# A change to a kernel

A Trainium2 kernel in raw Bass. Each change is traced through the code before it is run; then its result is given, and at the end why.

## The inputs

From the reference program:

~~~python
kernel_name = 'mk_adj_resnorm_d1_adj_256_0024ed'
_drawn_inputs = setup_inputs
def setup_inputs(seed: int = 0):
    np.random.seed(seed)
    _w = jnp.asarray
    def _rec_inputs():
        import jax
        import jax.numpy as jnp
        _gk = jax.random.key(seed)
        x = -0.0002144 + 1 * jax.random.normal(jax.random.fold_in(_gk, 1), (16, 1024, 256), jnp.float32)
        _a = jax.random.bernoulli(jax.random.fold_in(_gk, 2), 0.03125, (16, 1024, 1024))
        _a = jnp.logical_or(_a, jnp.swapaxes(_a, -1, -2))
        _a = jnp.logical_or(_a, jnp.eye(1024, dtype=bool))
        adj = _a.astype(jnp.int32)
        return x, adj
    x, adj = _rec_inputs()
    def _L0_gnn_setup():
        import jax, jax.numpy as jnp
        import numpy as np
        B, N, D, T = (512, 50, 256, 64)
        NEG = -9000000000000000.0
        LRELU_SLOPE = 0.2
        key = jax.random.key(seed)
        k0, k1, k2, k3, k4 = jax.random.split(key, 5)
        hidden = jax.random.normal(k0, (B, N, D), dtype=jnp.float32)
        adj = jax.random.randint(k1, (B, N, N), 0, 6, dtype=jnp.int32)
        A_interval = jax.random.uniform(k2, (B, N, N), dtype=jnp.float32)
        stdv = 1.0 / np.sqrt(D)
        a_rel = jax.random.uniform(k3, (5, D), dtype=jnp.float32, minval=-stdv, maxval=stdv)
        t_rel = jax.random.uniform(k4, (5, T), dtype=jnp.float32, minval=-stdv, maxval=stdv)
        time_w = jnp.asarray(1.0 / 10.0 ** np.linspace(0, 9, T, dtype=np.float32))
        return {'hidden': hidden, 'adj': adj, 'A_interval': A_interval, 'a_rel': a_rel, 't_rel': t_rel, 'time_w': time_w}
    _L0_gnn_all = _L0_gnn_setup()
    _L0_gnn_in = {k: v for k, v in _L0_gnn_all.items() if k in ('a_rel', 't_rel', 'time_w', )}
    del _L0_gnn_all
    return {
        "x": x,
        "adj": adj,
        "L0_gnn_a_rel": _L0_gnn_in["a_rel"],
        "L0_gnn_t_rel": _L0_gnn_in["t_rel"],
        "L0_gnn_time_w": _L0_gnn_in["time_w"],
    }
def setup_inputs(seed=0):
    import zlib
    import numpy as np
    out = dict(_drawn_inputs(seed))
    spreads = {}
    factors = {'L0_gnn_t_rel': 4.969, 'L0_gnn_time_w': 8.0}
    for name, (base, spread) in spreads.items():
        noise = np.random.default_rng([zlib.crc32(name.encode()), seed]).standard_normal(out[name].shape)
        drawn = base * np.exp(spread * noise) if base else spread * noise
        out[name] = jnp.asarray(drawn.astype(out[name].dtype))
    for name, factor in factors.items():
        out[name] = (out[name] * factor).astype(out[name].dtype)
    return out
~~~

## The kernel

This version passes the check below. Parts that the changes do not touch are left out, as marked.

~~~python
import math
from contextlib import ExitStack
import concourse.bass as bass
from concourse import mybir
ALU = mybir.AluOpType
ACT = mybir.ActivationFunctionType
AX_X = mybir.AxisListType.X
F32 = mybir.dt.float32
F32R = mybir.dt.float32r
BF16 = mybir.dt.bfloat16
I32 = mybir.dt.int32
P = 128
BANK = 512
NEG = -9.0e15
SLOPE = 0.2
EPS = 1e-5
MASKED = 2.0 ** 80
SUSPECT = 2.0 ** 78
ROUND = 1.5 * 2.0 ** 23
TWO_PI_HI = 6.28125
TWO_PI_MID = float.fromhex("0x1.fb4p-10")
TWO_PI_LO = 2.0 * math.pi - TWO_PI_HI - TWO_PI_MID
RSQRT_MAGIC = float(0x5F3759DF)
NEWTON_STEPS = 3
NEWTON_OPS = 3 + 3 * NEWTON_STEPS
SETS = [
    [[(1, 0, 2), (0, 0, 1)], [(2, 0, 3)]],
    [[(3, 0, 4)]],
    [[(4, 0, 3)]],
    [[(4, 3, 2)], [(5, 0, 3)]],
    [[(5, 3, 3)], [(6, 0, 4)]],
    [[(6, 4, 3)]],
    [[(7, 0, 4)]],
    [[(7, 4, 4)]],
]
GROUPS = sum(len(s) for s in SETS)
GROUPS_BEFORE = [sum(len(s) for s in SETS[:k]) for k in range(len(SETS))]
GROUPS_TO_ROW = [max(n + 1 for n, g in enumerate(sum(SETS, [])) if any(r == row for r, _, _ in g)) for row in range(8)]
ADJ_SLOTS = 4
PREP = 12
SCORES = 9
PAIR = 16
def triangle(row):
    return (2, 0)[row] if row < 2 else row * (row + 1) // 2
def relation_attention(nc: bass.Bass, x: bass.AP, adj: bass.AP, a_rel: bass.AP, t_rel: bass.AP, time_w: bass.AP,
                       out: bass.AP):
    B, N, D = x.shape
    R, T = t_rel.shape
    TILES = N // P
    ALL = B * TILES
    DC = D // P
    HALVES = N // BANK
    PER = BANK // P
    BLOCKS = triangle(TILES)
    assert TILES == len(SETS) and PAIR == 2 * TILES and ALL % PAIR == 0
    with ExitStack() as ctx:
        def sb(name, shape, dt=F32):
            return ctx.enter_context(nc.sbuf_tensor(name, shape, dt))
        def psum(name, shape):
            return ctx.enter_context(nc.psum_tensor(name, shape, F32))
        def sem(name):
            return ctx.enter_context(nc.semaphore(name))
# ... lines 63 to 71 left out
        x_rows = sb("x_rows", [P, PAIR, D])
# ... lines 73 to 84 left out
        pT_hi = sb("pT_hi", [P, 2, TILES, P], F32R)
        pT_lo = sb("pT_lo", [P, 2, TILES, P], F32R)
        y = sb("y", [P, 2, TILES, D])
        lows = sb("lows", [P, PAIR, 2])
        low = sb("low", [P, PAIR])
        sums = sb("sums", [P, PAIR])
        inv = sb("inv", [P, PAIR])
        stats = sb("stats", [P, PAIR, 6])
        moments = sb("moments", [P, 2, TILES, 2])
        rstd = sb("rstd", [P, 2, TILES])
        shift = sb("shift", [P, 2, TILES])
        newton = sb("newton", [P, TILES])
        extremes = sb("extremes", [P, 2, TILES])
# ... lines 98 to 101 left out
        ps_pT = psum("ps_pT", [P, TILES, P])
        ps_o = psum("ps_o", [P, D])
# ... lines 104 to 126 left out
        out_stored = [sem(f"out_stored_{k}") for k in range(2)]
# ... lines 128 to 141 left out
        low_ready = sem("low_ready")
        probs_ready = sem("probs_ready")
        pT_ready = sem("pT_ready")
        pT_hi_ready = sem("pT_hi_ready")
        pT_lo_ready = sem("pT_lo_ready")
        o_ready = sem("o_ready")
        inv_ready = sem("inv_ready")
        y_ready = sem("y_ready")
        stats_ready = sem("stats_ready")
        moments_ready = sem("moments_ready")
        extremes_step = sem("extremes_step")
        norm_step = sem("norm_step")
        norm_ready = sem("norm_ready")
# ... lines 155 to 181 left out
        g_rstd_step = sem("g_rstd_step")
# ... lines 183 to 186 left out
        def until(engine, semaphore, count, loop, per_pair):
            if loop is not None:
                engine.wait_ge(semaphore, loop * per_pair + count)
            elif count > 0:
                engine.wait_ge(semaphore, count)
        def until_all(engine, loop, *needs):
            if loop is None:
                for semaphore, count, per_pair in needs:
                    until(engine, semaphore, count, loop, per_pair)
                return
            values = [engine.to_reg(loop * per_pair + count) for _, count, per_pair in needs]
            engine.wait_ge(ident_ready, 1)
            for (semaphore, _, _), value in zip(needs, values):
                engine.wait_ge(semaphore, value)
        def steps(engine, step, first, last):
            for q in range(first, PAIR):
                step(q, None)
            with engine.Fori(1, ALL // PAIR - 1) as pair:
                for q in range(PAIR):
                    step(q, pair)
            for q in range(ALL - PAIR, last):
                step(q, None)
        def present(index, loop):
            return loop is not None or 0 <= index < ALL
        block = ctx.enter_context(nc.Block())
        @block.sync
        def _(sp):
            def at(index, loop, size):
                return bass.ds(loop * PAIR + index, size) if loop is not None else slice(index, index + size)
            def load_params():
                with nc.allow_non_contiguous_dma(reason="a few hundred words of parameters, once"):
                    for k in range(DC):
                        sp.dma_start(a_cols[:, k, :], a_rel[:, k * P:(k + 1) * P].rearrange("r d -> d r")).then_inc(params_loaded, 16)
                    sp.dma_start(t_cols[:], t_rel.rearrange("r t -> t r")).then_inc(params_loaded, 16)
                    sp.dma_start(w_col[:], time_w.rearrange("(t a) -> t a", a=1)).then_inc(params_loaded, 16)
            def step(q, loop):
                g = q + PREP + 2
                if g % 2 == 0 and present(g, loop):
                    until(sp, y_ready, g + 2 - PAIR, loop, PAIR)
                    sp.dma_start(x_rows[:, g % PAIR:g % PAIR + 2, :], x_blocks[:, at(g, loop, 2), :]).then_inc(x_loaded[g % PAIR // 2], 16)
                j = q + 5
                if present(j, loop):
                    until(sp, mask_ready, j - ADJ_SLOTS + 1, loop, PAIR)
                    sp.dma_start(adj_rows[:, j % ADJ_SLOTS, :], adj_tiles[:, at(j, loop, 1), :].rearrange("p a j -> p (a j)")).then_inc(adj_loaded[j % ADJ_SLOTS], 16)
                if q % TILES == 6 and present(q - TILES, loop):
                    done = q - 6 - TILES
                    until(sp, applied, done + TILES, loop, PAIR)
                    sp.dma_start(out_blocks[:, at(done, loop, TILES), :], y[:, done // TILES % 2, :, :]).then_inc(out_stored[done // TILES % 2], 16)
            def general():
                with sp.Fori(0, B) as b:
                    sp.dma_start(g_x, x_blocks[:, bass.ds(b * TILES, TILES), :]).then_inc(g_x_loaded, 16)
                    with sp.Fori(0, TILES) as t:
                        sp.dma_start(g_adj, adj_tiles[:, bass.ds(b * TILES + t, 1), :].rearrange("p a j -> p (a j)")).then_inc(g_adj_loaded, 16)
                        sp.wait_ge(g_normed, b * TILES + t + 1)
                        sp.dma_start(out_blocks[:, bass.ds(b * TILES + t, 1), :].rearrange("p a d -> p (a d)"), g_out).then_inc(g_stored, 16)
                sp.wait_ge(g_stored, 16 * ALL)
            for q in range(-PREP - 2, -PREP):
                step(q, None)
            load_params()
            steps(sp, step, -PREP, ALL + TILES - 1)
            for stored in out_stored:
                sp.wait_ge(stored, 8 * B)
            sp.wait_ge(flag_ready, 1)
            with sp.If(sp.value_load(flag[0:1, 0:1]) != 0):
                general()
        @block.gpsimd
        def _(pool):
            pool.memset(ident[:], 0.0).then_inc(ident_zero, 1)
            pool.wait_ge(ident_zero, 1)
            pool.affine_select(out=ident[:], in_=ident[:], compare_op=ALU.not_equal, fill=1.0, base=0,
                               pattern=[[-1, P]], channel_multiplier=1).then_inc(ident_ready, 1)
            def make_mask(j, loop):
                until_all(pool, loop, (adj_loaded[j % ADJ_SLOTS], 16 * (j // ADJ_SLOTS + 1), 16 * PAIR // ADJ_SLOTS), (low_ready, j - 1, PAIR))
                pool.tensor_scalar(mask[:, j % 2, :], adj_rows[:, j % ADJ_SLOTS, :], -1.0, -MASKED, ALU.add, ALU.mult).then_inc(mask_ready, 1)
            def split_x(g, loop):
                half, c = g // TILES % 2, g % TILES
                until_all(pool, loop, (x_loaded[g % PAIR // 2], 16 * (g // PAIR + 1), 16),
                          (o_ready, (g // TILES - 1) * TILES, PAIR))
                pool.tensor_scalar(x_hi[:, half, c, :], x_rows[:, g % PAIR, :], 1.0, 1.0, ALU.mult, ALU.mult).then_inc(x_hi_ready, 1)
                until(pool, x_hi_ready, g + 1, loop, PAIR)
                pool.tensor_tensor(x_lo[:, half, c, :], x_rows[:, g % PAIR, :], x_hi[:, half, c, :].bitcast(F32),
                                   ALU.subtract).then_inc(x_lo_ready, 1)
            def split_ax(g, loop):
                until(pool, ax_hi_ready, g + 1, loop, PAIR)
                pool.tensor_tensor(ax_lo[:, g % TILES, :, :], ax[:, g % 2, :, :], ax_hi[:, g % TILES, :, :].bitcast(F32),
                                   ALU.subtract).then_inc(ax_lo_ready, 1)
            def apply_norm(g, loop):
                half, c = g // TILES % 2, g % TILES
                until_all(pool, loop, (norm_ready, g // TILES + 1, 2))
                pool.tensor_scalar(y[:, half, c, :], y[:, half, c, :], rstd[:, half, c:c + 1], shift[:, half, c:c + 1],
                                   ALU.mult, ALU.add).then_inc(applied, 1)
            def step(q, loop):
                if present(q + 2, loop):
                    make_mask(q + 2, loop)
                if present(q + PREP, loop):
                    split_ax(q + PREP, loop)
                if present(q + TILES, loop):
                    split_x(q + TILES, loop)
                if 1 <= q % TILES <= 4:
                    for g in range(2):
                        g += q - q % TILES - TILES + 2 * (q % TILES - 1)
                        if present(g, loop):
                            apply_norm(g, loop)
            steps(pool, step, -PREP, ALL + TILES - 1)
        @block.scalar
        def _(act):
            act.wait_ge(angles_ready, 1)
            act.activation(phase[:, 1, :], phase[:, 0, :], ACT.Sin).then_inc(cosines_ready, 1)
            def copy_pT(q, loop):
                for h in range(HALVES):
                    until(act, pT_ready, 2 * q + h + 1, loop, 2 * PAIR)
                    if h == 0:
                        until(act, o_ready, q - 1, loop, PAIR)
                    act.activation(pT_hi[:, q % 2, h * PER:(h + 1) * PER, :], ps_pT[:, h * PER:(h + 1) * PER, :],
                                   ACT.Copy).then_inc(pT_hi_ready, 1)
            def slopes(s, loop):
                for k, group in enumerate(SETS[s % TILES]):
# ... lines 304 to 307 left out
                    act.activation(slope[:, n % 2, 0:width], ps_scores[:, n % 2, 0:width], ACT.Identity,
                                   bias=neg_c[:, 1:2], scale=SLOPE).then_inc(slope_ready, 1)
            def copy_xT(g, loop):
                until(act, xT_ready, g + 1, loop, PAIR)
                until(act, group_multiplied, (g // TILES - 1) * GROUPS, loop, 2 * GROUPS)
                c = g % TILES * P
                act.activation(xT_hi[:, g // TILES % 2, :, c:c + P], ps_x[:], ACT.Copy).then_inc(xT_hi_ready, 1)
            def exponentials(q, loop):
                until(act, low_ready, q + 1, loop, PAIR)
                act.activation(probs[:, q % 2, :], probs[:, q % 2, :], ACT.Exp, bias=low[:, q % PAIR:q % PAIR + 1],
                               scale=-1.0, accum_out=sums[:, q % PAIR:q % PAIR + 1]).then_inc(probs_ready, 1)
            def copy_ax(g, loop):
                until(act, ax_ready, g + 1, loop, PAIR)
                until(act, group_multiplied, (g // TILES - 1) * GROUPS + GROUPS_TO_ROW[g % TILES], loop, 2 * GROUPS)
                act.activation(ax_hi[:, g % TILES, :, :], ax[:, g % 2, :, :], ACT.Copy).then_inc(ax_hi_ready, 1)
            def step(q, loop):
                if present(q, loop):
                    copy_pT(q, loop)
                if present(q + PREP, loop):
                    copy_xT(q + PREP, loop)
                if present(q + 1, loop):
                    exponentials(q + 1, loop)
                if present(q + PREP, loop):
                    copy_ax(q + PREP, loop)
                if q == -SCORES:
                    act.wait_ge(c_ready, 3)
                if present(q + SCORES, loop):
                    slopes(q + SCORES, loop)
            def general():
                with act.Fori(0, B) as b:
                    for k in range(DC):
                        for h in range(HALVES):
                            act.wait_ge(g_xT_ready, b * (DC * HALVES) + (k * HALVES + h + 1))
                            act.activation(g_xT[:, k, h * BANK:(h + 1) * BANK],
                                           ps_pT[:, h * PER:(h + 1) * PER, :].rearrange("p c i -> p (c i)"),
                                           ACT.Copy).then_inc(g_xT_copied, 1)
                    with act.Fori(0, TILES) as t:
                        g = b * TILES + t
                        for r in range(R):
                            act.wait_ge(g_scores_ready, g * R + (r + 1))
                            if r > 0:
                                act.wait_ge(g_leaky_ready, g * R + r)
                            act.activation(g_biased, ps_sT[:], ACT.Identity, bias=c_all[:, r:r + 1]).then_inc(g_biased_ready, 1)
                        act.wait_ge(g_low_ready, g + 1)
                        act.activation(g_alpha, g_alpha, ACT.Exp, bias=low[:, 0:1], accum_out=sums[:, 0:1]).then_inc(g_probs_ready, 1)
                        act.wait_ge(g_pT_ready, g + 1)
                        act.activation(g_pT, ps_pT[:], ACT.Copy).then_inc(g_pT_copied, 1)
            steps(act, step, -PREP, ALL)
            act.wait_ge(flag_ready, 1)
            with act.If(act.value_load(flag[0:1, 0:1]) != 0):
                general()
        @block.vector
        def _(dve):
            def newton_rsqrt(after, result, value, tmp):
                after(dve.tensor_scalar(value, value, EPS, None, ALU.add))
                after(dve.tensor_scalar(result.bitcast(I32), value.bitcast(I32), 1, None, ALU.logical_shift_right))
                after(dve.tensor_scalar(result.bitcast(I32), result.bitcast(I32), -1.0, RSQRT_MAGIC, ALU.mult, ALU.add))
                for _ in range(NEWTON_STEPS):
                    after(dve.tensor_tensor(tmp, result, result, ALU.mult))
                    after(dve.scalar_tensor_tensor(out=tmp, in0=tmp, scalar=-0.5, in1=value, op0=ALU.mult, op1=ALU.mult))
                    after(dve.scalar_tensor_tensor(out=result, in0=tmp, scalar=1.5, in1=result, op0=ALU.add, op1=ALU.mult))
            def parameters():
                dve.memset(ones[:], 1.0).then_inc(setup_step, 1)
                dve.memset(extremes[:], 0.0).then_inc(setup_step, 1)
                for r in range(R):
                    dve.memset(phase[:, 2, r:r + 1], float(r + 1)).then_inc(setup_step, 1)
                count = R + 2
                dve.wait_ge(setup_step, count)
                dve.wait_ge(params_loaded, 16 * (DC + 2))
                def after(instruction):
                    nonlocal count
                    count += 1
                    instruction.then_inc(setup_step, 1)
                    dve.wait_ge(setup_step, count)
                for k in range(DC):
                    after(dve.tensor_scalar(neg_a[:, k, :], ones[:], a_cols[:, k, 0:1], -1.0, ALU.mult, ALU.mult))
                angle, turns = phase[:, 0, :], phase[:, 1, :]
                after(dve.tensor_scalar(angle, phase[:, 2, :], w_col[:, 0:1], None, ALU.mult))
                after(dve.tensor_scalar(turns, angle, 1.0 / (2.0 * math.pi), ROUND, ALU.mult, ALU.add))
                after(dve.tensor_scalar(turns, turns, -ROUND, None, ALU.add))
                for part in (TWO_PI_HI, TWO_PI_MID, TWO_PI_LO):
                    after(dve.scalar_tensor_tensor(out=angle, in0=turns, scalar=-part, in1=angle, op0=ALU.mult, op1=ALU.add))
                after(dve.scalar_tensor_tensor(out=angle, in0=angle, scalar=-1.0, in1=angle, op0=ALU.mult, op1=ALU.max))
                dve.tensor_scalar(angle, angle, -1.0, math.pi / 2, ALU.mult, ALU.add).then_inc(angles_ready, 1)
            def time_terms():
                dve.wait_ge(cosines_ready, 1)
                dve.tensor_tensor(phase[:, 3, :], phase[:, 1, :], t_cols[:], ALU.mult).then_inc(time_terms_ready, 1)
                dve.wait_ge(c_summed, 1)
                dve.tensor_copy(c_all[:], ps_o[:, 0:R]).then_inc(c_ready, 1)
                dve.wait_ge(c_ready, 1)
                dve.tensor_scalar(neg_c[:, 0:1], c_all[:, 0:1], -1.0, None, ALU.mult).then_inc(c_ready, 1)
                dve.tensor_scalar(neg_c[:, 1:2], c_all[:, 0:1], -SLOPE, None, ALU.mult).then_inc(c_ready, 1)
                dve.wait_ge(c_ready, 3)
            def lower_pT(q, loop):
                for h in range(HALVES):
                    c = slice(h * PER, (h + 1) * PER)
                    until(dve, pT_hi_ready, 2 * q + h + 1, loop, 2 * PAIR)
                    dve.tensor_tensor(pT_lo[:, q % 2, c, :], ps_pT[:, c, :], pT_hi[:, q % 2, c, :].bitcast(F32),
                                      ALU.subtract).then_inc(pT_lo_ready, 1)
            def mask_scores(q, loop):
                t, slot = q % TILES, q % PAIR
                split = (t + 1) * P
                until_all(dve, loop, (mask_ready, q + 1, PAIR), (group_stored, (q // TILES + 1) * GROUPS, 2 * GROUPS),
                          (pT_ready, 2 * q - 2, 2 * PAIR))
                own = scores[:, q // TILES % 2, triangle(t):triangle(t) + t + 1, :].rearrange("p c i -> p (c i)")
                first = dve.tensor_tensor_reduce(out=probs[:, q % 2, 0:split], in0=own, in1=mask[:, q % 2, 0:split],
                                                 scale=1.0, scalar=3.0e38, op0=ALU.add, op1=ALU.min,
                                                 accum_out=lows[:, slot, 0:1] if t < TILES - 1 else low[:, slot:slot + 1])
                if t == TILES - 1:
                    first.then_inc(low_ready, 1)
                    return
                until_all(dve, loop, (sT_ready, q // TILES * (TILES - 1) + t + 1, 2 * (TILES - 1)))
                dve.tensor_tensor_reduce(out=probs[:, q % 2, split:N], in0=ps_sT[:, split:N], in1=mask[:, q % 2, split:N],
                                         scale=1.0, scalar=3.0e38, op0=ALU.add, op1=ALU.min,
                                         accum_out=lows[:, slot, 1:2]).then_inc(masked_part, 1)
                until(dve, masked_part, q // TILES * (TILES - 1) + t + 1, loop, 2 * (TILES - 1))
                dve.tensor_tensor(low[:, slot:slot + 1], lows[:, slot, 0:1], lows[:, slot, 1:2], ALU.min).then_inc(low_ready, 1)
            def store_scores(s, loop):
                for k, group in enumerate(SETS[s % TILES]):
                    n = s // TILES * GROUPS + GROUPS_BEFORE[s % TILES] + k
                    row, column, _ = group[0]
                    count = sum(count for _, _, count in group)
                    place = triangle(row) + column
                    until(dve, slope_ready, n + 1, loop, 2 * GROUPS)
                    dve.scalar_tensor_tensor(out=scores[:, s // TILES % 2, place:place + count, :].rearrange("p c i -> p (c i)"),
                                             in0=ps_scores[:, n % 2, 0:count * P], scalar=neg_c[:, 0:1],
                                             in1=slope[:, n % 2, 0:count * P], op0=ALU.add, op1=ALU.min).then_inc(group_stored, 1)
            def scale_x(g, loop):
                c = g % TILES * P
                until(dve, xT_hi_ready, g + 1, loop, PAIR)
                until(dve, ax_lo_ready, g - 1, loop, PAIR)
                dve.tensor_tensor(ax[:, g % 2, :, :], ps_x[:], neg_a[:], ALU.mult).then_inc(ax_ready, 1)
                dve.tensor_tensor(xT_lo[:, g // TILES % 2, :, c:c + P], ps_x[:],
                                  xT_hi[:, g // TILES % 2, :, c:c + P].bitcast(F32), ALU.subtract).then_inc(xT_lo_ready, 1)
            def residual(q, loop):
                half, t, slot = q // TILES % 2, q % TILES, q % PAIR
                until(dve, probs_ready, q + 1, loop, PAIR)
                dve.reciprocal(inv[:, slot:slot + 1], sums[:, slot:slot + 1]).then_inc(inv_ready, 1)
                until(dve, inv_ready, q + 1, loop, PAIR)
                until(dve, o_ready, q + 1, loop, PAIR)
                if t == 0:
                    until(dve, out_stored[half], 16 * (q // PAIR), loop, 16)
                dve.scalar_tensor_tensor(out=y[:, half, t, :], in0=ps_o[:], scalar=inv[:, slot:slot + 1],
                                         in1=x_rows[:, slot, :], op0=ALU.mult, op1=ALU.add).then_inc(y_ready, 1)
            def row_moments(q, loop):
                half, t, slot = q // TILES % 2, q % TILES, q % PAIR
                until(dve, y_ready, q + 1, loop, PAIR)
                dve.bn_stats(stats[:, slot, :], y[:, half, t, :]).then_inc(stats_ready, 1)
                until_all(dve, loop, (stats_ready, q + 1, PAIR))
                dve.bn_aggr(moments[:, half, t, :], stats[:, slot, :]).then_inc(moments_ready, 1)
            def normalisers(n, loop):
                half = n % 2
                until(dve, moments_ready, (n + 1) * TILES, loop, PAIR)
                done = n * (NEWTON_OPS + 1)
                def after(instruction):
                    nonlocal done
                    done += 1
                    instruction.then_inc(norm_step, 1)
                    until(dve, norm_step, done, loop, 2 * (NEWTON_OPS + 1))
                newton_rsqrt(after, rstd[:, half, :], moments[:, half, :, 1], newton[:])
                after(dve.scalar_tensor_tensor(out=shift[:, half, :], in0=moments[:, half, :, 0], scalar=-1.0,
                                               in1=rstd[:, half, :], op0=ALU.mult, op1=ALU.mult))
                for k, op in enumerate((ALU.min, ALU.max)):
                    until(dve, extremes_step, 2 * n + k, loop, 4)
                    dve.tensor_tensor(extremes[:, k, :], extremes[:, k, :], low[:, half * TILES:(half + 1) * TILES],
                                      op).then_inc(extremes_step, 1)
                dve.engine_nop().then_inc(norm_ready, 1)
            def step(q, loop):
                if q == -SCORES - 1:
                    time_terms()
                if present(q + 1, loop):
                    mask_scores(q + 1, loop)
                if present(q, loop):
                    lower_pT(q, loop)
                if present(q + PREP, loop):
                    scale_x(q + PREP, loop)
                if present(q - 1, loop):
                    residual(q - 1, loop)
                    row_moments(q - 1, loop)
                if present(q + SCORES, loop):
                    store_scores(q + SCORES, loop)
                if q % TILES == 0 and present(q - TILES, loop):
                    normalisers(q // TILES - 1, loop)
            def raise_flag():
                dve.wait_ge(extremes_step, 2 * B)
                dve.tensor_reduce(suspect[:, 0:1], extremes[:, 0, :], AX_X, ALU.min).then_inc(suspect_step, 1)
                dve.tensor_reduce(suspect[:, 1:2], extremes[:, 1, :], AX_X, ALU.max).then_inc(suspect_step, 1)
                dve.wait_ge(suspect_step, 2)
                dve.tensor_scalar(suspect[:, 0:1], suspect[:, 0:1], -1.0, None, ALU.mult).then_inc(suspect_step, 1)
                dve.wait_ge(suspect_step, 3)
                dve.tensor_tensor(suspect[:, 2:3], suspect[:, 0:1], suspect[:, 1:2], ALU.max).then_inc(suspect_step, 1)
                dve.wait_ge(suspect_step, 4)
                dve.tensor_scalar(suspect[:, 3:4], suspect[:, 2:3], SUSPECT, None, ALU.is_ge).then_inc(suspect_ready, 1)
                dve.wait_ge(suspects_summed, 1)
                dve.tensor_copy(flag[:], ps_x[0:1, 0, 0:1]).then_inc(flag_ready, 1)
            def general():
                with dve.Fori(0, B) as b:
                    with dve.Fori(0, TILES) as t:
                        g = b * TILES + t
                        dve.wait_ge(g_xT_copied, b * (DC * HALVES) + DC * HALVES)
                        for r in range(R):
                            for k in range(DC):
                                last = dve.tensor_scalar(g_ax[:, r, k, :], g_xT[:, k, bass.ds(t * P, P)], a_cols[:, k, r:r + 1],
                                                         None, ALU.mult)
                        last.then_inc(g_ax_ready, 1)
                        dve.memset(g_alpha, NEG).then_inc(g_cleared, 1)
                        dve.wait_ge(g_cleared, g + 1)
                        dve.wait_ge(g_adj_loaded, g * 16 + 16)
                        for r in range(R):
                            if r > 0:
                                dve.wait_ge(g_selected, g * R + r)
                            dve.tensor_scalar(g_is_rel, g_adj, float(r + 1), None, ALU.is_equal).then_inc(g_is_rel_ready, 1)
                            dve.wait_ge(g_biased_ready, g * R + (r + 1))
                            dve.scalar_tensor_tensor(out=g_leaky, in0=g_biased, scalar=SLOPE, in1=g_biased,
                                                     op0=ALU.mult, op1=ALU.max).then_inc(g_leaky_ready, 1)
                            dve.wait_ge(ident_ready, 1)
                            dve.wait_ge(g_leaky_ready, g * R + (r + 1))
                            dve.wait_ge(g_is_rel_ready, g * R + (r + 1))
                            dve.copy_predicated(g_alpha, g_is_rel, g_leaky).then_inc(g_selected, 1)
                        dve.wait_ge(g_selected, g * R + R)
                        dve.tensor_reduce(inv[:, 0:1], g_alpha, AX_X, ALU.max).then_inc(g_peak, 1)
                        dve.wait_ge(g_peak, g + 1)
                        dve.tensor_scalar(low[:, 0:1], inv[:, 0:1], -1.0, None, ALU.mult).then_inc(g_low_ready, 1)
                        dve.wait_ge(g_probs_ready, g + 1)
                        dve.reciprocal(inv[:, 1:2], sums[:, 0:1]).then_inc(g_inv_ready, 1)
                        dve.wait_ge(g_inv_ready, g + 1)
                        dve.wait_ge(g_o_ready, g + 1)
                        dve.scalar_tensor_tensor(out=g_y, in0=ps_o[:], scalar=inv[:, 1:2],
                                                 in1=g_x[:, bass.ds(t, 1), :].rearrange("p a d -> p (a d)"),
                                                 op0=ALU.mult, op1=ALU.add).then_inc(g_y_ready, 1)
                        dve.wait_ge(g_y_ready, g + 1)
                        dve.bn_stats(stats[:, 0, :], g_y).then_inc(g_stats_ready, 1)
                        dve.wait_ge(ident_ready, 1)
                        dve.wait_ge(g_stats_ready, g + 1)
                        dve.bn_aggr(moments[:, 0, 0, :], stats[:, 0, :]).then_inc(g_moments_ready, 1)
                        dve.wait_ge(g_moments_ready, g + 1)
                        done = 0
                        def after(instruction):
                            nonlocal done
                            done += 1
                            instruction.then_inc(g_rstd_step, 1)
                            dve.wait_ge(g_rstd_step, g * NEWTON_OPS + done)
                        newton_rsqrt(after, rstd[:, 0, 0:1], moments[:, 0, 0, 1:2], newton[:, 0:1])
                        dve.tensor_scalar(g_out, g_y, moments[:, 0, 0, 0:1], rstd[:, 0, 0:1], ALU.subtract, ALU.mult).then_inc(g_normed, 1)
                        dve.wait_ge(g_stored, g * 16 + 16)
            parameters()
            steps(dve, step, -PREP, ALL + 1)
            raise_flag()
            dve.wait_ge(flag_ready, 1)
            with dve.If(dve.value_load(flag[0:1, 0:1]) != 0):
                for stored in out_stored:
                    dve.wait_ge(stored, 8 * B)
                general()
        @block.tensor
        def _(pe):
# ... lines 563 to 598 left out
            def transpose_x(g, loop):
                until(pe, x_loaded[g % PAIR // 2], 16 * (g // PAIR + 1), loop, 16)
                until(pe, xT_lo_ready, g, loop, PAIR)
                for d in range(DC):
                    last = pe.transpose(ps_x[:, d, :], x_rows[:, g % PAIR, d * P:(d + 1) * P], ident[:])
                last.then_inc(xT_ready, 1)
            def attend(q, loop):
                half = q // TILES % 2
                until(pe, x_lo_ready, (q // TILES + 1) * TILES, loop, PAIR)
                until(pe, y_ready, q, loop, PAIR)
                for c in range(TILES):
                    if c % PER == 0:
                        until(pe, pT_lo_ready, 2 * q + c // PER + 1, loop, 2 * PAIR)
                    for m, (left, right) in enumerate(((pT_hi, x_hi), (pT_hi, x_lo), (pT_lo, x_hi))):
                        last = pe.matmul(ps_o[:], left[:, q % 2, c, :], right[:, half, c, :],
                                         start=(c == 0 and m == 0), stop=(c == TILES - 1 and m == 2))
                last.then_inc(o_ready, 1)
            def step(q, loop):
                if q == -SCORES - 1:
                    pe.wait_ge(time_terms_ready, 1)
                    pe.matmul(ps_o[:, 0:R], ones[0:T, :], phase[:, 3, :], start=True, stop=True).then_inc(c_summed, 1)
                if present(q + 1, loop):
                    transpose_scores(q + 1, loop)
                if present(q, loop):
                    transpose_probs(q, loop)
                if present(q + PREP, loop):
                    transpose_x(q + PREP, loop)
                if present(q - 1, loop):
                    attend(q - 1, loop)
                if present(q + SCORES, loop):
                    multiply_scores(q + SCORES, loop)
            def general():
                with pe.Fori(0, B) as b:
                    pe.wait_ge(g_x_loaded, b * 16 + 16)
                    for k in range(DC):
                        for h in range(HALVES):
                            if k + h > 0:
                                pe.wait_ge(g_xT_copied, b * (DC * HALVES) + (k * HALVES + h))
                            for c in range(h * PER, (h + 1) * PER):
                                last = pe.transpose(ps_pT[:, c, :], g_x[:, c, k * P:(k + 1) * P], ident[:])
                            last.then_inc(g_xT_ready, 1)
                    with pe.Fori(0, TILES) as t:
                        g = b * TILES + t
                        pe.wait_ge(g_ax_ready, g + 1)
                        for r in range(R):
                            if r > 0:
                                pe.wait_ge(g_biased_ready, g * R + r)
                            for h in range(HALVES):
                                for k in range(DC):
                                    last = pe.matmul(ps_sT[:, h * BANK:(h + 1) * BANK], g_ax[:, r, k, :],
                                                     g_xT[:, k, h * BANK:(h + 1) * BANK], start=(k == 0), stop=(k == DC - 1))
                            last.then_inc(g_scores_ready, 1)
                        pe.wait_ge(g_probs_ready, g + 1)
                        for c in range(TILES):
                            last = pe.transpose(ps_pT[:, c, :], g_alpha[:, c * P:(c + 1) * P], ident[:])
                        last.then_inc(g_pT_ready, 1)
                        pe.wait_ge(g_pT_copied, g + 1)
                        for c in range(TILES):
                            last = pe.matmul(ps_o[:], g_pT[:, c, :], g_x[:, c, :], start=(c == 0), stop=(c == TILES - 1))
                        last.then_inc(g_o_ready, 1)
# ... lines 659 to 664 left out
_INS = ["x", "adj", "L0_gnn_a_rel", "L0_gnn_t_rel", "L0_gnn_time_w"]
def kernel(**inputs):
# ... lines 667 to 672 left out
    for name in _INS:
        a = _np.ascontiguousarray(inputs[name])
        arrays[f"in_{name}_dram"] = a
        args.append(nc.dram_tensor(f"in_{name}_dram", a.shape, _mybir.dt.from_np(a.dtype), kind="ExternalInput").ap())
    shape = tuple(inputs["x"].shape)
    args.append(nc.dram_tensor("out_0_dram", shape, _mybir.dt.float32, kind="ExternalOutput").ap())
# ... lines 679 to 682 left out
~~~

## The check

Each version is built for the chip and then run in the instruction-level simulator with its race detector on. The run must end, and the outputs must be finite and agree with the reference within bounds. A version can fail by a data race, a semaphore race, a deadlock, NaN or inf, wrong values, a read of memory that it has not written, or a refusal by the build. The simulator fills memory that was never written with NaN and refuses most reads of bytes that still belong to an earlier tile.

## Change 1, to the kernel above

~~~diff
--- before.py
+++ after.py
@@ -23,6 +23,7 @@
 RSQRT_MAGIC = float(0x5F3759DF)
 NEWTON_STEPS = 3
 NEWTON_OPS = 3 + 3 * NEWTON_STEPS
+PLACES = 7
 SETS = [
     [[(1, 0, 2), (0, 0, 1)], [(2, 0, 3)]],
     [[(3, 0, 4)]],
@@ -37,6 +38,7 @@
 GROUPS_BEFORE = [sum(len(s) for s in SETS[:k]) for k in range(len(SETS))]
 GROUPS_TO_ROW = [max(n + 1 for n, g in enumerate(sum(SETS, [])) if any(r == row for r, _, _ in g)) for row in range(8)]
 ADJ_SLOTS = 4
+APPLIED = [(), (), (), (), (0, 1, 2), (3, 4, 5), (6, 7), ()]
 PREP = 12
 SCORES = 9
 PAIR = 16
@@ -145,6 +147,7 @@
         pT_hi_ready = sem("pT_hi_ready")
         pT_lo_ready = sem("pT_lo_ready")
         o_ready = sem("o_ready")
+        o_scaled = sem("o_scaled")
         inv_ready = sem("inv_ready")
         y_ready = sem("y_ready")
         stats_ready = sem("stats_ready")
@@ -228,8 +231,8 @@
                 if present(j, loop):
                     until(sp, mask_ready, j - ADJ_SLOTS + 1, loop, PAIR)
                     sp.dma_start(adj_rows[:, j % ADJ_SLOTS, :], adj_tiles[:, at(j, loop, 1), :].rearrange("p a j -> p (a j)")).then_inc(adj_loaded[j % ADJ_SLOTS], 16)
-                if q % TILES == 6 and present(q - TILES, loop):
-                    done = q - 6 - TILES
+                if q % TILES == TILES - 1 and present(q + 1 - 2 * TILES, loop):
+                    done = q + 1 - 2 * TILES
                     until(sp, applied, done + TILES, loop, PAIR)
                     sp.dma_start(out_blocks[:, at(done, loop, TILES), :], y[:, done // TILES % 2, :, :]).then_inc(out_stored[done // TILES % 2], 16)
             def general():
@@ -243,7 +246,7 @@
             for q in range(-PREP - 2, -PREP):
                 step(q, None)
             load_params()
-            steps(sp, step, -PREP, ALL + TILES - 1)
+            steps(sp, step, -PREP, ALL + TILES)
             for stored in out_stored:
                 sp.wait_ge(stored, 8 * B)
             sp.wait_ge(flag_ready, 1)
@@ -270,6 +273,10 @@
                 until(pool, ax_hi_ready, g + 1, loop, PAIR)
                 pool.tensor_tensor(ax_lo[:, g % TILES, :, :], ax[:, g % 2, :, :], ax_hi[:, g % TILES, :, :].bitcast(F32),
                                    ALU.subtract).then_inc(ax_lo_ready, 1)
+            def add_x(q, loop):
+                until(pool, o_scaled, q + 1, loop, PAIR)
+                pool.tensor_tensor(y[:, q // TILES % 2, q % TILES, :], y[:, q // TILES % 2, q % TILES, :], x_rows[:, q % PAIR, :],
+                                   ALU.add).then_inc(y_ready, 1)
             def apply_norm(g, loop):
                 half, c = g // TILES % 2, g % TILES
                 until_all(pool, loop, (norm_ready, g // TILES + 1, 2))
@@ -282,11 +289,12 @@
                     split_ax(q + PREP, loop)
                 if present(q + TILES, loop):
                     split_x(q + TILES, loop)
-                if 1 <= q % TILES <= 4:
-                    for g in range(2):
-                        g += q - q % TILES - TILES + 2 * (q % TILES - 1)
-                        if present(g, loop):
-                            apply_norm(g, loop)
+                if present(q - 1, loop):
+                    add_x(q - 1, loop)
+                for c in APPLIED[q % TILES]:
+                    g = q - q % TILES - TILES + c
+                    if present(g, loop):
+                        apply_norm(g, loop)
             steps(pool, step, -PREP, ALL + TILES - 1)
         @block.scalar
         def _(act):
@@ -320,6 +328,13 @@
                 until(act, ax_ready, g + 1, loop, PAIR)
                 until(act, group_multiplied, (g // TILES - 1) * GROUPS + GROUPS_TO_ROW[g % TILES], loop, 2 * GROUPS)
                 act.activation(ax_hi[:, g % TILES, :, :], ax[:, g % 2, :, :], ACT.Copy).then_inc(ax_hi_ready, 1)
+            def scale_o(q, loop):
+                until(act, inv_ready, q + 1, loop, PAIR)
+                until(act, o_ready, q + 1, loop, PAIR)
+                if q % TILES == 0:
+                    until(act, out_stored[q // TILES % 2], 16 * (q // PAIR), loop, 16)
+                act.activation(y[:, q // TILES % 2, q % TILES, :], ps_o[:], ACT.Copy,
+                               scale=inv[:, q % PAIR:q % PAIR + 1]).then_inc(o_scaled, 1)
             def step(q, loop):
                 if present(q, loop):
                     copy_pT(q, loop)
@@ -329,6 +344,8 @@
                     exponentials(q + 1, loop)
                 if present(q + PREP, loop):
                     copy_ax(q + PREP, loop)
+                if present(q - 1, loop):
+                    scale_o(q - 1, loop)
                 if q == -SCORES:
                     act.wait_ge(c_ready, 3)
                 if present(q + SCORES, loop):
@@ -352,20 +369,24 @@
                         act.activation(g_alpha, g_alpha, ACT.Exp, bias=low[:, 0:1], accum_out=sums[:, 0:1]).then_inc(g_probs_ready, 1)
                         act.wait_ge(g_pT_ready, g + 1)
                         act.activation(g_pT, ps_pT[:], ACT.Copy).then_inc(g_pT_copied, 1)
-            steps(act, step, -PREP, ALL)
+            steps(act, step, -PREP, ALL + 1)
             act.wait_ge(flag_ready, 1)
             with act.If(act.value_load(flag[0:1, 0:1]) != 0):
                 general()
         @block.vector
         def _(dve):
-            def newton_rsqrt(after, result, value, tmp):
-                after(dve.tensor_scalar(value, value, EPS, None, ALU.add))
-                after(dve.tensor_scalar(result.bitcast(I32), value.bitcast(I32), 1, None, ALU.logical_shift_right))
-                after(dve.tensor_scalar(result.bitcast(I32), result.bitcast(I32), -1.0, RSQRT_MAGIC, ALU.mult, ALU.add))
-                for _ in range(NEWTON_STEPS):
-                    after(dve.tensor_tensor(tmp, result, result, ALU.mult))
-                    after(dve.scalar_tensor_tensor(out=tmp, in0=tmp, scalar=-0.5, in1=value, op0=ALU.mult, op1=ALU.mult))
-                    after(dve.scalar_tensor_tensor(out=result, in0=tmp, scalar=1.5, in1=result, op0=ALU.add, op1=ALU.mult))
+            def newton_rsqrt(k, result, value, tmp):
+                if k == 0:
+                    return dve.tensor_scalar(value, value, EPS, None, ALU.add)
+                if k == 1:
+                    return dve.tensor_scalar(result.bitcast(I32), value.bitcast(I32), 1, None, ALU.logical_shift_right)
+                if k == 2:
+                    return dve.tensor_scalar(result.bitcast(I32), result.bitcast(I32), -1.0, RSQRT_MAGIC, ALU.mult, ALU.add)
+                if k % 3 == 0:
+                    return dve.tensor_tensor(tmp, result, result, ALU.mult)
+                if k % 3 == 1:
+                    return dve.scalar_tensor_tensor(out=tmp, in0=tmp, scalar=-0.5, in1=value, op0=ALU.mult, op1=ALU.mult)
+                return dve.scalar_tensor_tensor(out=result, in0=tmp, scalar=1.5, in1=result, op0=ALU.add, op1=ALU.mult)
             def parameters():
                 dve.memset(ones[:], 1.0).then_inc(setup_step, 1)
                 dve.memset(extremes[:], 0.0).then_inc(setup_step, 1)
@@ -398,12 +419,11 @@
                 dve.tensor_scalar(neg_c[:, 0:1], c_all[:, 0:1], -1.0, None, ALU.mult).then_inc(c_ready, 1)
                 dve.tensor_scalar(neg_c[:, 1:2], c_all[:, 0:1], -SLOPE, None, ALU.mult).then_inc(c_ready, 1)
                 dve.wait_ge(c_ready, 3)
-            def lower_pT(q, loop):
-                for h in range(HALVES):
-                    c = slice(h * PER, (h + 1) * PER)
-                    until(dve, pT_hi_ready, 2 * q + h + 1, loop, 2 * PAIR)
-                    dve.tensor_tensor(pT_lo[:, q % 2, c, :], ps_pT[:, c, :], pT_hi[:, q % 2, c, :].bitcast(F32),
-                                      ALU.subtract).then_inc(pT_lo_ready, 1)
+            def lower_pT(q, h, loop):
+                c = slice(h * PER, (h + 1) * PER)
+                until(dve, pT_hi_ready, 2 * q + h + 1, loop, 2 * PAIR)
+                dve.tensor_tensor(pT_lo[:, q % 2, c, :], ps_pT[:, c, :], pT_hi[:, q % 2, c, :].bitcast(F32),
+                                  ALU.subtract).then_inc(pT_lo_ready, 1)
             def mask_scores(q, loop):
                 t, slot = q % TILES, q % PAIR
                 split = (t + 1) * P
@@ -420,6 +440,10 @@
                 dve.tensor_tensor_reduce(out=probs[:, q % 2, split:N], in0=ps_sT[:, split:N], in1=mask[:, q % 2, split:N],
                                          scale=1.0, scalar=3.0e38, op0=ALU.add, op1=ALU.min,
                                          accum_out=lows[:, slot, 1:2]).then_inc(masked_part, 1)
+            def join_lows(q, loop):
+                t, slot = q % TILES, q % PAIR
+                if t == TILES - 1:
+                    return
                 until(dve, masked_part, q // TILES * (TILES - 1) + t + 1, loop, 2 * (TILES - 1))
                 dve.tensor_tensor(low[:, slot:slot + 1], lows[:, slot, 0:1], lows[:, slot, 1:2], ALU.min).then_inc(low_ready, 1)
             def store_scores(s, loop):
@@ -439,55 +463,65 @@
                 dve.tensor_tensor(ax[:, g % 2, :, :], ps_x[:], neg_a[:], ALU.mult).then_inc(ax_ready, 1)
                 dve.tensor_tensor(xT_lo[:, g // TILES % 2, :, c:c + P], ps_x[:],
                                   xT_hi[:, g // TILES % 2, :, c:c + P].bitcast(F32), ALU.subtract).then_inc(xT_lo_ready, 1)
-            def residual(q, loop):
-                half, t, slot = q // TILES % 2, q % TILES, q % PAIR
+            def invert(q, loop):
                 until(dve, probs_ready, q + 1, loop, PAIR)
-                dve.reciprocal(inv[:, slot:slot + 1], sums[:, slot:slot + 1]).then_inc(inv_ready, 1)
-                until(dve, inv_ready, q + 1, loop, PAIR)
-                until(dve, o_ready, q + 1, loop, PAIR)
-                if t == 0:
-                    until(dve, out_stored[half], 16 * (q // PAIR), loop, 16)
-                dve.scalar_tensor_tensor(out=y[:, half, t, :], in0=ps_o[:], scalar=inv[:, slot:slot + 1],
-                                         in1=x_rows[:, slot, :], op0=ALU.mult, op1=ALU.add).then_inc(y_ready, 1)
+                dve.reciprocal(inv[:, q % PAIR:q % PAIR + 1], sums[:, q % PAIR:q % PAIR + 1]).then_inc(inv_ready, 1)
+            def row_stats(q, loop):
+                until(dve, y_ready, q + 1, loop, PAIR)
+                dve.bn_stats(stats[:, q % PAIR, :], y[:, q // TILES % 2, q % TILES, :]).then_inc(stats_ready, 1)
             def row_moments(q, loop):
-                half, t, slot = q // TILES % 2, q % TILES, q % PAIR
-                until(dve, y_ready, q + 1, loop, PAIR)
-                dve.bn_stats(stats[:, slot, :], y[:, half, t, :]).then_inc(stats_ready, 1)
                 until_all(dve, loop, (stats_ready, q + 1, PAIR))
-                dve.bn_aggr(moments[:, half, t, :], stats[:, slot, :]).then_inc(moments_ready, 1)
-            def normalisers(n, loop):
+                dve.bn_aggr(moments[:, q // TILES % 2, q % TILES, :], stats[:, q % PAIR, :]).then_inc(moments_ready, 1)
+            def normaliser(q, place, loop):
+                k = (q % TILES - 2) * PLACES + place
+                n = q // TILES - 1
+                if not 0 <= k <= NEWTON_OPS or not present(n * TILES, loop):
+                    return
                 half = n % 2
-                until(dve, moments_ready, (n + 1) * TILES, loop, PAIR)
-                done = n * (NEWTON_OPS + 1)
-                def after(instruction):
-                    nonlocal done
-                    done += 1
-                    instruction.then_inc(norm_step, 1)
-                    until(dve, norm_step, done, loop, 2 * (NEWTON_OPS + 1))
-                newton_rsqrt(after, rstd[:, half, :], moments[:, half, :, 1], newton[:])
-                after(dve.scalar_tensor_tensor(out=shift[:, half, :], in0=moments[:, half, :, 0], scalar=-1.0,
-                                               in1=rstd[:, half, :], op0=ALU.mult, op1=ALU.mult))
+                mean, var = moments[:, half, :, 0], moments[:, half, :, 1]
+                if k == 0:
+                    until(dve, moments_ready, (n + 1) * TILES, loop, PAIR)
+                else:
+                    until(dve, norm_step, n * NEWTON_OPS + k, loop, 2 * NEWTON_OPS)
+                if k < NEWTON_OPS:
+                    newton_rsqrt(k, rstd[:, half, :], var, newton[:]).then_inc(norm_step, 1)
+                else:
+                    dve.scalar_tensor_tensor(out=shift[:, half, :], in0=mean, scalar=-1.0, in1=rstd[:, half, :],
+                                             op0=ALU.mult, op1=ALU.mult).then_inc(norm_ready, 1)
+            def batch_extremes(n, loop):
                 for k, op in enumerate((ALU.min, ALU.max)):
-                    until(dve, extremes_step, 2 * n + k, loop, 4)
-                    dve.tensor_tensor(extremes[:, k, :], extremes[:, k, :], low[:, half * TILES:(half + 1) * TILES],
+                    until(dve, extremes_step, 2 * n + k - 1, loop, 4)
+                    dve.tensor_tensor(extremes[:, k, :], extremes[:, k, :], low[:, n % 2 * TILES:(n % 2 + 1) * TILES],
                                       op).then_inc(extremes_step, 1)
-                dve.engine_nop().then_inc(norm_ready, 1)
             def step(q, loop):
                 if q == -SCORES - 1:
                     time_terms()
                 if present(q + 1, loop):
                     mask_scores(q + 1, loop)
+                normaliser(q, 0, loop)
                 if present(q, loop):
-                    lower_pT(q, loop)
+                    invert(q, loop)
+                if present(q + 1, loop):
+                    join_lows(q + 1, loop)
+                normaliser(q, 1, loop)
+                if present(q, loop):
+                    lower_pT(q, 0, loop)
+                    normaliser(q, 2, loop)
+                    lower_pT(q, 1, loop)
+                normaliser(q, 3, loop)
                 if present(q + PREP, loop):
                     scale_x(q + PREP, loop)
-                if present(q - 1, loop):
-                    residual(q - 1, loop)
-                    row_moments(q - 1, loop)
+                normaliser(q, 4, loop)
+                if present(q - 2, loop):
+                    row_stats(q - 2, loop)
+                normaliser(q, 5, loop)
                 if present(q + SCORES, loop):
                     store_scores(q + SCORES, loop)
-                if q % TILES == 0 and present(q - TILES, loop):
-                    normalisers(q // TILES - 1, loop)
+                normaliser(q, 6, loop)
+                if present(q - 2, loop):
+                    row_moments(q - 2, loop)
+                if q % TILES == 4 and present(q - 4 - TILES, loop):
+                    batch_extremes(q // TILES - 1, loop)
             def raise_flag():
                 dve.wait_ge(extremes_step, 2 * B)
                 dve.tensor_reduce(suspect[:, 0:1], extremes[:, 0, :], AX_X, ALU.min).then_inc(suspect_step, 1)
@@ -541,17 +575,13 @@
                         dve.wait_ge(g_stats_ready, g + 1)
                         dve.bn_aggr(moments[:, 0, 0, :], stats[:, 0, :]).then_inc(g_moments_ready, 1)
                         dve.wait_ge(g_moments_ready, g + 1)
-                        done = 0
-                        def after(instruction):
-                            nonlocal done
-                            done += 1
-                            instruction.then_inc(g_rstd_step, 1)
-                            dve.wait_ge(g_rstd_step, g * NEWTON_OPS + done)
-                        newton_rsqrt(after, rstd[:, 0, 0:1], moments[:, 0, 0, 1:2], newton[:, 0:1])
+                        for k in range(NEWTON_OPS):
+                            newton_rsqrt(k, rstd[:, 0, 0:1], moments[:, 0, 0, 1:2], newton[:, 0:1]).then_inc(g_rstd_step, 1)
+                            dve.wait_ge(g_rstd_step, g * NEWTON_OPS + (k + 1))
                         dve.tensor_scalar(g_out, g_y, moments[:, 0, 0, 0:1], rstd[:, 0, 0:1], ALU.subtract, ALU.mult).then_inc(g_normed, 1)
                         dve.wait_ge(g_stored, g * 16 + 16)
             parameters()
-            steps(dve, step, -PREP, ALL + 1)
+            steps(dve, step, -PREP, ALL + 5)
             raise_flag()
             dve.wait_ge(flag_ready, 1)
             with dve.If(dve.value_load(flag[0:1, 0:1]) != 0):
@@ -605,7 +635,7 @@
             def attend(q, loop):
                 half = q // TILES % 2
                 until(pe, x_lo_ready, (q // TILES + 1) * TILES, loop, PAIR)
-                until(pe, y_ready, q, loop, PAIR)
+                until(pe, o_scaled, q, loop, PAIR)
                 for c in range(TILES):
                     if c % PER == 0:
                         until(pe, pT_lo_ready, 2 * q + c // PER + 1, loop, 2 * PAIR)
~~~

### Trace

1. The hunks in order.
 - Constants: `PLACES = 7`, and `APPLIED`, a table by `q % TILES`.
 - New semaphore `o_scaled`.
 - SP: the output store moves from `q % TILES == 6` to `q % TILES == TILES - 1`, with `done = q + 1 - 2 * TILES`. SP now runs to `ALL + TILES`.
 - Pool: new `add_x` adds `x_rows` into `y` in place and increments `y_ready`. `apply_norm` is spread by `APPLIED`.
 - ACT: new `scale_o` reads `ps_o` and `inv`, writes `y`, increments `o_scaled`. ACT runs to `ALL + 1`.
 - DVE: `newton_rsqrt` returns one numbered instruction. `lower_pT` takes one half. `join_lows` is split out of `mask_scores`. `residual` becomes `invert`. Statistics are split into `row_stats` and `row_moments` at `q - 2`. `normaliser(q, place, loop)` issues one op of a batch's chain. `batch_extremes` is separate. `general` is adapted. DVE runs to `ALL + 5`.
 - PE: `attend` waits on `o_scaled` instead of `y_ready`.

2. Constants: x is (16, 1024, 256), so B = 16, TILES = 8, ALL = 128, PAIR = 16 and NEWTON_OPS = 12. `steps` unrolls q up to 15, loops pair 1 to 6 with q from 0 to 15, then unrolls q from 112 to last - 1. For DVE the last q is 132.

3. Store index. The old form at q = 14 gave done = 14 - 6 - 8 = 0. The new form at q = 15 gives 15 + 1 - 16 = 0, with a wait for `applied` ≥ 8. For the last batch q = 135 gives done = 120, and SP ends at 135. In the loop q = 7 gives done = -8, the previous pair's second half, and `-8 // 8 % 2` = 1. The index is right.

4. Are all eight tiles normalised on Pool? For batch 0, q = 12 gives g = 12 - 4 - 8 + (0, 1, 2), q = 13 gives 3, 4, 5 and q = 14 gives 6, 7. For batch 15, q = 132, 133 and 134 are all within Pool's `ALL + TILES - 1` = 135. Complete.

5. Who writes `y` before each read? `scale_o(q)` waits for `inv_ready` q + 1 and `o_ready` q + 1, and for tile 0 of a batch for `out_stored`. `add_x(q)` waits for `o_scaled` q + 1, `row_stats(q)` for `y_ready` q + 1. The sequence is matmul, ACT, Pool, DVE, each step semaphored. ScalarE may read PSUM, and Pool touches only SBUF in `add_x`. The [P, 1] scale is an allowed pointer operand by the Trainium skill's page on ScalarE.

6. Can PE overwrite `ps_o` under ACT's read? `until(pe, o_scaled, q, ...)` makes `attend(q)` wait for the scaling of tile q - 1, the last reader. `x_rows` is reloaded only after `y_ready`, now incremented by Pool's own read in `add_x`. Both close.

7. Does the new Pool/ACT/SP order block at `out_stored`? ACT step 17 runs `scale_o(16)` and needs batch 0 stored. SP stores it at q = 15 after `applied` 8, which Pool produces at q = 14. Pool step 14 needs adj tile 16, issued at SP q = 11. No cycle at that point.

8. `inv` slot reuse: `invert(q)` rewrites the slot `scale_o(q - 16)` read. DVE has by then passed `row_stats(q - 16)`, whose `y_ready` wait follows `o_scaled`. Ordered.

9. `batch_extremes`: `until(dve, extremes_step, 2 * n + k - 1, ...)`. For n = 1, k = 0 needs the increment of n = 0, k = 0, which is number 1 = 2 + 0 - 1. For k = 1 it needs number 2 = 2 + 1 - 1. The row's previous write is covered. Total increments are 32 = 2B, with n = 15 at q = 132, whose `present(120)` holds. Good.

10. `normaliser`: k = (q % 8 - 2) * 7 + place. At q % 8 = 2, places 0 to 6 give k = 0 to 6. At q % 8 = 3, places 0 to 5 give k = 7 to 12, and place 6 gives 13, rejected. For n = 0, q = 10: k = 0 waits `moments_ready` ≥ 8. The eighth `row_moments` is tile 7 at q = 9, issued before. k = 1 waits `norm_step` ≥ 1, and so on to k = 12, which waits ≥ 12 and increments `norm_ready` once. Correct on the first batch.

11. A middle trip: loop pair 1, q = 2 gives n = -1, half = 1. k = 3 waits 24 + (-12 + 3) = 15. Batch 0 gave 12 and k = 0, 1, 2 of batch 1 give 15. Satisfied. Every place is reached, since `present(q, loop)` is true in the loop.

12. Is every place reached on the last trip? Place 2 stands inside the tile guard:
 `if present(q, loop):` / `lower_pT(q, 0, loop)` / `normaliser(q, 2, loop)` / `lower_pT(q, 1, loop)`.
 Batch n = 15 is handled where q // 8 - 1 = 15, at q = 130 and 131. There loop is None, and `present(130, None)` is `0 <= 130 < 128`, false. So `normaliser(130, 2, None)` is never called, although its own test `present(n * TILES, loop)` = `present(120)` would have allowed it.

13. Consequence in counts: fifteen earlier batches give `norm_step` = 15 * 12 = 180. At q = 130, place 0 issues k = 0 (181), place 1 waits 181 and issues k = 1 (182). k = 2, the multiply by -1 plus `RSQRT_MAGIC`, is not issued. Place 3 has k = 3 and executes `until(dve, norm_step, 15 * 12 + 3, None, ...)`, a wait for ≥ 183. The only other increments of `norm_step` in the printed code come from later instructions of this same DVE stream. The value stays at 182 and the wait never ends.

14. What hangs with it: Pool at q = 132 waits for `norm_ready` ≥ 16, which has 15. SP at q = 135 waits for `applied` ≥ 128. ACT waits for `flag_ready`, set only after DVE's `raise_flag`. No engine can release DVE. k = 9, at q = 131 place 2, would be missing in the same way.

15. Does anything fail earlier? `join_lows` waits `masked_part` with the old count before reading `lows`. For t = 7 `mask_scores` increments `low_ready` and `join_lows` returns. `rstd` and `moments` reuse is ordered through `out_stored`, `applied` and `norm_ready`. `newton` reuse follows k = 12's wait for all twelve steps. `transpose_probs`, `transpose_scores`, `multiply_scores` and parts of `slopes` are left out, and nothing is inferred from them.

16. Weighing: the streamed part appears ordered for fifteen batches. The missed place for the last batch is certain on every schedule, because the count is fixed by the unrolled code. The forecast is that DVE stops at `norm_step` ≥ 183 with 182 reached, and the run does not end.

Verdict before the run: it deadlocks (chance of passing: 2 in 100).

### Result

The version deadlocked.

~~~text
DeadlockException: Deadlock detected!
simulate(): machine quiescent with 29 timeline(s) still parked — deadlock:
  core 0 I-1183: parked on SemWait { wait: SyncWait { sync_type: semaphore, id: 150, ant_name: Some("norm_ready"), wait_mode: sem_ge_imm, wait_value: Some(16), wait_reg: None }, receive_overhead_ns: 35 }
  core 0 I-2338: parked on SemWait { wait: SyncWait { sync_type: semaphore, id: 155, ant_name: Some("flag_ready"), wait_mode: sem_ge_imm, wait_value: Some(1), wait_reg: None }, receive_overhead_ns: 4 }
  core 0 I-360: parked on SemWait { wait: SyncWait { sync_type: semaphore, id: 151, ant_name: Some("applied"), wait_mode: sem_ge_imm, wait_value: Some(128), wait_reg: None }, receive_overhead_ns: 0 }
  core 0 I-4074: parked on SemWait { wait: SyncWait { sync_type: semaphore, id: 149, ant_name: Some("norm_step"), wait_mode: sem_ge_imm, wait_value: Some(183), wait_reg: None }, receive_overhead_ns: 7 }
[cut]
~~~

## Trying a fix

Steps 12 and 13 found this fault: the message parks I-4074 on `norm_step` at 183, and `norm_ready` 16, `applied` 128 and `flag_ready` 1 match step 14. The message is cut after four waits. Place 2 must run without the tile guard.

~~~diff
--- before.py
+++ after.py
@@ -507,5 +507,6 @@
                 if present(q, loop):
                     lower_pT(q, 0, loop)
-                    normaliser(q, 2, loop)
+                normaliser(q, 2, loop)
+                if present(q, loop):
                     lower_pT(q, 1, loop)
                 normaliser(q, 3, loop)
~~~

At q = 130 and 131 place 2 now issues k = 2 and k = 9, so `norm_step` reaches 192 and `norm_ready` reaches 16. While `present(q, loop)` holds, the instruction order is unchanged, and negative batches are still rejected inside `normaliser`. The remaining risk is a race or wrong value that the deadlock hid, including in left-out lines; the printed counts show none. Chance of passing: 90 in 100.

The patched version passed the check.

The run confirms that the chain of the last batch completes and that no race or wrong value lay behind the deadlock on this input; it was not run on a chip. The patch cures the fault: k = 2 and k = 9 of batch 15 are now issued. It adds no wait beyond those that these two calls bring with them, for `norm_step` ≥ 182 and ≥ 189, and keeps place 2 between the two halves of `lower_pT`, so nothing of the change is given up.

## Why change 1 failed

The rule comes from the code: a call's enclosing guard must hold wherever the work inside it is due. `normaliser` tests the batch by `present(n * TILES, loop)`, but place 2 stood under the test of tile q. Inside the loop `present` is always true. Before the change the whole chain ran in `normalisers`, under `present(q - TILES, loop)`, the batch's own test.

A chip would hang too, though this was not run. The Trainium skill's page on debugging hangs lists an unsatisfiable set of semaphore waits as a cause.

The trace in hindsight. The forecast was right, and by the real cause. Steps 12 and 13 decided it, by the guard at q = 130 and the count against the next wait, and both hold. Step 14 foretold the other printed waits. Its missing k = 9 has the same cause, and the patched version does not have it. The patched version, which differs only in that guard, also ran without a report on the orders weighed in steps 3 to 11 and 15. Step 15 named left-out functions, and the verdict did not rest on them.

To carry over. When a serial chain for an earlier batch is spread between guarded pieces of a software pipeline, evaluate each call's enclosing guard in the drain steps after the last tile, and compare the increments issued with the next wait's count.
